# A change to a kernel

A Trainium2 kernel in raw Bass. Each change is traced through the code before it is run; then its result is given, and at the end why.

## The inputs

From the reference program:

~~~python
kernel_name = 'mk_gnn_preln_d4_gnn_r16_ca5f5a'
~~~

The reference program's inputs, by name, type and shape:

~~~text
x: float32 [6250, 128]
src: int32 [206250]
dst: int32 [206250]
edge_attr_10: float32 [206250, 10]
edge_weight: float32 [206250]
L0_gnn_weight: float32 [128, 128]
L0_gnn_bias: float32 [128]
L0_gnn_gamma: float32 [128]
L0_gnn_beta: float32 [128]
L1_gnn_Wq: float32 [128, 128]
L1_gnn_bq: float32 [128]
L1_gnn_Wk: float32 [128, 128]
L1_gnn_bk: float32 [128]
L1_gnn_Wv: float32 [128, 128]
L1_gnn_bv: float32 [128]
L1_gnn_We: float32 [128, 10]
L1_gnn_Wskip: float32 [128, 128]
L1_gnn_bskip: float32 [128]
L1_gnn_gamma: float32 [128]
L1_gnn_beta: float32 [128]
L2_gnn_W: float32 [128, 128]
L2_gnn_b: float32 [128]
L3_gnn_W: float32 [128, 128]
L3_gnn_W_self: float32 [128, 128]
~~~

## The kernel

This version passes the check below. Parts that the changes do not touch are left out, as marked.

~~~python
from contextlib import ExitStack
import concourse.bass as bass
from concourse import mybir
f32, bf16, i32, i16 = mybir.dt.float32, mybir.dt.bfloat16, mybir.dt.int32, mybir.dt.int16
ALU = mybir.AluOpType
ACT = mybir.ActivationFunctionType
AX = mybir.AxisListType
ENG = mybir.EngineType
P = 128
CH = 16
GR = 4
TABLES = 8
MASKED = 1.0e30
NOTHING = 1.0e29
LN_EPS = BN_EPS = 1e-5
def gnn_kernel(nc, x, src, dst, ea, ew, w0, b0, g0, be0, wq, bq, wk, bk, wv, bv, we, wskip, bskip,
               g1, be1, w2, b2, w3, wself, out):
    N, F = x.shape
    E = src.shape[0]
    ED = ea.shape[1]
    assert F == P
    W = (N + P - 1) // P
    NP = W * P
    T = (E + P - 1) // P
    PB = (T + W - 1 + P - 1) // P
    PC = PB * P
    NCH = PC // CH
    assert NCH % 2 == 0
    X1 = 1 + ED
    FX = F + X1
    SCALE = float(F) ** -0.5
    FAR = 1 << 13
    assert FAR >= NP + P
    FULL = N // P
    REST = N - FULL * P
    BLK = [(b, min(4, W - b)) for b in range(0, W, 4)]
    NB = len(BLK)
    QB = [(b, min(3, W - b)) for b in range(0, W, 3)]
    NQ = len(QB)
    def dram(name, shape, dt):
        return nc.dram_tensor(name, shape, dt).ap()
    src_t, dst_all = dram("src_tiles", [PC, P], i32), dram("dst_tiles", [PC + 1, P], i32)
    dst_t = dst_all[0:PC, :]
    ew_t, ea_t = dram("weight_tiles", [PC, P], f32), dram("attr_tiles", [PC, P * ED], f32)
    ea_p = dram("attr_pairs", [PC, P * ED], f32)
    src_p = dram("src_pairs", [PC, P], f32)
    loc_p = dram("local_dst_pairs", [PC, P], bf16)
    win_d = dram("window_of_pair", [PC, 1], i16)
    ew_pc = dram("weight_columns", [P, PC], f32)
    table = [dram(f"gather_table{l}", [NP, F], f32) for l in range(3)]
    sums = [dram(f"scattered_sums{k}", [NP + P, F], f32) for k in range(TABLES)]
    ctx = ExitStack()
    with ctx:
        def sb(name, shape, dt=f32):
            return ctx.enter_context(nc.sbuf_tensor(name, shape, dt))
        def sem(name):
            return ctx.enter_context(nc.semaphore(name))
        X = sb("X", [P, W, F])
        NH = max(W * F, CH * FX + CH * P + 8 * P + 2 * GR * P)
        NR1 = max((3 * W * FX + 1) // 2, 5 * CH * P, 5 * PC, 2 * TABLES * 4 * P)
        hflat = sb("H", [P, NH])[:, :]
        H = hflat[:, 0:W * F].rearrange("p (w f) -> p w f", f=F)
        HT = sb("HT", [P, max(NP, 2 * P * ED + PC, 2 * PC, 3 * CH * P)])[:, :]
        accflat = sb("ACC", [P, max(W * FX, 2 * PC)])[:, :]
        ACC = accflat[:, 0:W * FX].rearrange("p (w f) -> p w f", f=FX)
        r1 = sb("R1", [P, NR1])[:, :]
        R2 = sb("R2", [P, 2 * CH * P], f32)
        G = sb("G", [P, CH, FX])
        loc_c = sb("loc_c", [P, PC])
        idx_c = sb("idx_c", [P, PC], i32)
        win = sb("win", [1, PC], i16)
        idx_f = sb("idx_f", [P, 2, CH], i32)
        col_f = sb("col_f", [P, 2, 3, CH])
        aux_c = sb("aux_c", [P, PC])
# ... lines 75 to 78 left out
        row = sb("row", [P, 1])
        ident = sb("ident", [P, P])
        ident_b = sb("ident_b", [P, P], bf16)
        ones = sb("ones", [P, P])
        ones_b = sb("ones_b", [P, 1], bf16)
# ... lines 84 to 91 left out
        WT = sb("WT", [P, 4, P])
        C = sb("C", [P, FX])
        VX = sb("VX", [P, X1])
        VXT = sb("VXT", [X1, P])
        r2b = R2[:, :].bitcast(bf16)
        def pairs(ap):
            return ap.rearrange("p (b e) -> p b e", e=P)
# ... lines 99 to 118 left out
        number, count, total, start, order = (R2[:, P + 3 * W1 + k:P + 3 * W1 + k + 1] for k in range(5))
        at = P + 3 * W1 + 5
        attr_s = R2[:, at:at + CH * ED].rearrange("p (c a) -> p c a", a=ED)
        at += CH * ED
        place_s, src_s, dst_s = (R2[:, at + k * CH:at + (k + 1) * CH].bitcast(i32) for k in range(3))
        ew_s = R2[:, at + 3 * CH:at + 4 * CH]
        cmp_k = R2[:, 0:K1 * PB].rearrange("p (k b) -> p k b", b=PB)
        cmp_p = R2[:, 0:K1 * PB].rearrange("p (b k) -> p b k", k=K1)
        counts = r1[:, 0:PC]
        counts_t = pairs(r1[:, PC:2 * PC])
        selector = r1[:, 2 * PC:2 * PC + PB * W].rearrange("p (b w) -> p b w", w=W)
        onehot = R2[:, :].rearrange("p (u j n) -> p u j n", u=2, j=CH)
        onehot_b = r2b[:, 0:2 * CH * P].rearrange("p (u j n) -> p u j n", u=2, j=CH)
        G_plain = [G[:, :, :], r1[:, 0:CH * FX].rearrange("p (j f) -> p j f", f=FX)]
        Q3 = r1.bitcast(bf16)[:, 0:3 * W * FX].rearrange("p (t w f) -> p t w f", t=3, w=W)
        QT = accflat[:, 0:NP]
        member = r2b[:, 0:2 * CH * P].rearrange("p (u j e) -> p u j e", u=2, j=CH)
        penalty = r2b[:, 2 * CH * P:4 * CH * P].rearrange("p (u j e) -> p u j e", u=2, j=CH)
        G_att = [G[:, :, :], hflat[:, 0:CH * FX].rearrange("p (j f) -> p j f", f=FX)]
        at = CH * FX
        locrow = hflat[:, at:at + CH * P].bitcast(bf16).rearrange("p (u m) -> p u m", u=2)
        at += CH * P
        Eb = hflat[:, at:at + 2 * P].rearrange("p (j e) -> p j e", e=P)
        at += 2 * P
        ET = hflat[:, at:at + 4 * P].rearrange("p (j n) -> p j n", n=P)
        at += 4 * P
        masked = hflat[:, at:at + 2 * P].rearrange("p (j e) -> p j e", e=P)
        at += 2 * P
        ST = hflat[:, at:at + P].bitcast(bf16)[0:3 * GR, :].rearrange("r (g e) -> r g e", g=2)
        at += P
        pick = hflat[:, at:at + GR * P // 2].bitcast(bf16)[0:3 * GR, :].rearrange("r (j n) -> r j n", j=GR)
        at += GR * P // 2
        assert at <= NH
        winrow = R2[:, 0:PC // 2].bitcast(i16)
        qrem = R2[:, 0:6 * FX].rearrange("p (i f) -> p i f", f=FX)
        EXT = r1[0:X1, 0:NP]
        srcrow = r1[:, 0:2 * CH * P].rearrange("p (u m) -> p u m", u=2)
        same = r1[:, 2 * CH * P:4 * CH * P].rearrange("p (u j e) -> p u j e", u=2, j=CH)
        cmb = r1[:, 4 * CH * P:5 * CH * P].rearrange("p (j e) -> p j e", e=P)
        ysc = HT[:, 0:2 * CH * P].rearrange("p (u j f) -> p u j f", u=2, j=CH)
        earlier = HT[:, 2 * CH * P:3 * CH * P].rearrange("p (j e) -> p j e", e=P)
        blkbuf = r1[:, 0:2 * TABLES * 4 * P].rearrange("p (u k w f) -> p u k w f", u=2, k=TABLES, w=4)
        H3T = r1[:, 0:NP]
        AGT = hflat[:, 0:NP]
        unordered = sb("unordered", [P, 1], i32)
        dump = sb("dump", [P, 1])
        junk = sb("junk", [P, 2, FX])
        parts = sb("parts", [P, 2, 3 * GR], bf16)
        rem_s = sb("rem_s", [P, 2, GR])
        picks = sb("picks", [P, GR])
        lower = sb("lower", [P, P])
        psum = ctx.enter_context(nc.psum_tensor("psum", [P, 8, 512], f32))
        rows_ps = psum[0:3 * GR, 4, P:P + P // 2].bitcast(bf16)
        def bank4(b):
            return psum[:, b, :].rearrange("p (k f) -> p k f", f=P)
        def dep(s):
            return psum[:, s // 3, (s % 3) * FX:(s % 3 + 1) * FX]
        s_w = sem("weights_loaded")
        s_wt = sem("weights_transposed")
# ... lines 178 to 231 left out
        s_use = sem("rows_used")
# ... lines 233 to 256 left out
        s_dot = sem("score_ready")
# ... lines 258 to 260 left out
        s_slo = sem("scores_low_part")
        s_str = sem("score_parts_transposed")
# ... lines 263 to 266 left out
        s_exp = sem("exponentials_ready")
        s_c = sem("correction_ready")
        s_et = sem("exponentials_transposed")
        s_etc = sem("exponentials_copied")
        s_acc = sem("attention_added")
# ... lines 272 to 288 left out
        TAIL = T * P - E
        assert 0 < TAIL and 0 < REST
        fills = []
        for t, fill, m, end in ((src_t, zeros[:, :].bitcast(i32), 1, PC), (dst_all, far[:, :], 1, PC + 1),
                                (ew_t, zeros[:, :], 1, PC), (ea_t, zeros[:, :], ED, PC)):
            width = P * m
            for r0, r1_, c0 in [(T - 1, T, (P - TAIL) * m)] + [(r, min(r + P, end), 0) for r in range(T, end, P)]:
                for c in range(c0, width, P):
                    n = min(P, width - c)
                    fills.append((t[r0:r1_, c:c + n], fill[0:r1_ - r0, 0:n]))
        WEIGHTS = 16 * (7 + 1 + 9 + 3)
        PADS = 16 * (4 + len(fills))
        def load_windows(eng, first, n):
            return nc.values_load_multi_w_load_instructions(
                win[0:1, bass.ds(first, n)], engines=[eng], min_val=0, max_val=W - 1,
                skip_runtime_bounds_check_because="a count of at most W - 1 boundaries")[1]
        def load_flag(eng):
            return nc.values_load_multi_w_load_instructions(
                unordered[0:1, 0:1], engines=[eng], min_val=0, max_val=P,
                skip_runtime_bounds_check_because="a count of partitions")[1][0]
        LAST = 12
        TURNS = (PC - LAST - 33) // 32 + 1
        assert PC >= 64
        def there(i, k):
            return not isinstance(i, int) or 0 <= i + k < PC
        def peeled(i):
            return isinstance(i, int)
        def attention(eng, body):
            for k in range(-4, LAST):
                body(0, k)
            with eng.Fori(0, 32 * (TURNS - 1) + 1, 32) as i:
                for k in range(LAST, LAST + 32):
                    body(i, k)
            for k in range(LAST, PC + LAST - 32 * TURNS):
                body(32 * TURNS, k)
        def loop(eng, body, n, *args, first=0):
            with eng.Fori(first, n - 2 * CH + 1, 2 * CH) as i:
                for u in range(2):
                    body(i, u, *args)
        @block.sync
        def _(sp):
# ... lines 330 to 370 left out
            def load_attention(i, u):
                sp.wait_ge(s_mem, i + CH * u + CH)
                rows = loc_p[bass.ds(i + CH * u, CH), :].rearrange("(a j) e -> a (j e)", a=1)
                sp.dma_start(locrow[:, u, :], rows.broadcast_to([P, CH * P])).then_inc(s_lr[u], 2 * CH)
                sp.wait_ge(s_use, PC + i + CH * u + CH)
                sp.dma_start(G_att[u][:, :, F + 1:FX],
                             ea_p[bass.ds(i + CH * u, CH), :].rearrange("j (e a) -> e j a", a=ED)).then_inc(s_ea[u], 2 * CH)
            loop(sp, load_attention, PC)
            sp.wait_ge(s_acc, PC)
            sp.wait_ge(s_ewp, 16)
            sp.dma_start(aux_c[:, :], ew_pc).then_inc(s_aux, 16)
            sp.wait_ge(s_h, 3)
            def load_src_rows(i, u):
                sp.wait_ge(s_m2, i + CH * u + CH)
                rows = src_p[bass.ds(i + CH * u, CH), :].rearrange("(a j) e -> a (j e)", a=1)
                sp.dma_start(srcrow[:, u, :], rows.broadcast_to([P, CH * P])).then_inc(s_sr[u], 2 * CH)
            loop(sp, load_src_rows, PC)
            for k in range(TABLES):
# ... lines 389 to 403 left out
        def _(pool):
# ... lines 405 to 408 left out
            with pool.If(load_flag(ENG.Pool) > 0):
                pool.dma_start(ea_p, ea_t).then_inc(s_copy, 16)
                pool.wait_ge(s_copy, 16)
                with pool.Fori(0, PC - CH + 1, CH) as c:
                    linear_attr = ea_p.rearrange("r (e a) -> (r e) a", a=ED).rearrange("(p c) a -> p c a", p=P)
                    pool.dma_start(attr_s, linear_attr[:, bass.ds(c, CH), :]).then_inc(s_stage, CH)
                    for o, a in ((place_s, place), (src_s, src_l), (dst_s, dst_l), (ew_s, ew_l)):
                        nc.gpsimd.tensor_copy(o, a[:, bass.ds(c, CH)]).then_inc(s_take, CH // 4)
                    pool.wait_ge(s_stage, c + CH)
                    pool.wait_ge(s_take, c + CH)
# ... lines 419 to 430 left out
            for b in range(PB):
                tile = bass.IndirectOffsetOnAxis(ap=toff[:, b:b + 1], axis=0)
                for t, rows in ((dst_t, rows_dst.bitcast(i32)), (src_t, rows_src.bitcast(i32)), (ew_t, rows_ew)):
                    pool.indirect_dma_start(out=rows[:, b, :], out_offset=None, in_=t, in_offset=tile).then_inc(s_rows, 16)
            for b in range(PB):
                tile = bass.IndirectOffsetOnAxis(ap=toff[:, b:b + 1], axis=0)
# ... lines 437 to 440 left out
                pool.indirect_dma_start(out=rows_ea[:, b % 2, :], out_offset=None, in_=ea_t, in_offset=tile).then_inc(s_eag[b % 2], 16)
            def gather(i, u, rows, slots, base):
                if not isinstance(i, int):
                    for q in range(4):
                        pool.wait_ge(s_g[4 * u + q], 2 * base + 2 * i)
                pool.sem_inc(s_claim, 1)
                nc.gpsimd.tensor_copy(idx_f[:, u, :], idx_c[:, bass.ds(i + CH * u, CH)]).then_inc(s_idx, CH)
                for q in range(4):
                    pool.wait_ge(s_use, base + i + CH * u + 4 * q + 4)
                    if q == 0:
                        pool.wait_ge(s_idx, base + i + CH * u + CH)
# ... lines 452 to 464 left out
            def scatter(i, u):
                for j in range(CH):
                    if j == 0:
                        pool.wait_ge(s_ix2, i + CH * u + CH)
                    if j % 4 == 0:
                        pool.wait_ge(s_yc, i + CH * u + j + 4)
                    if u + j // TABLES > 0 or not isinstance(i, int):
                        pool.wait_ge(s_sc[j % TABLES], (i + CH * u) * (16 // TABLES) + 16 * (j // TABLES))
                    pool.sem_inc(s_clm2, 1)
                    node = bass.IndirectOffsetOnAxis(ap=idx_f[:, u, j:j + 1], axis=0)
                    pool.indirect_dma_start(out=sums[j % TABLES], out_offset=node, in_=ysc[:, u, j, :],
                                            in_offset=None, compute_op=ALU.add).then_inc(s_sc[j % TABLES], 16)
# ... lines 477 to 484 left out
        def _(v):
            steps = [0]
            def step(ins):
                steps[0] += 1
                ins.then_inc(s_d, 1)
                v.wait_ge(s_d, steps[0])
            def tt(o, a, b, op):
                return v.tensor_tensor(o, a, b, op)
            def ts(o, a, s1, s2, op0, op1=ALU.bypass):
                return v.tensor_scalar(o, a, s1, s2, op0, op1)
            def reduce(o, a, op=ALU.add):
                return v.tensor_reduce(out=o, in_=a, op=op, axis=AX.X)
# ... lines 497 to 533 left out
            def placing(base, k, m):
                n = [0]
                def do(ins):
                    n[0] += 1
                    ins.then_inc(s_vp, 1)
                    v.wait_ge(s_vp, base + k * m + n[0])
                return do
# ... lines 541 to 596 left out
            PG = (PB + 3) // 4
# ... lines 598 to 602 left out
            def degree_one_hots(i, u):
                v.wait_ge(s_dm, i + CH * u + CH)
                tt(onehot_b[:, u], loc_c[:, bass.ds(i + CH * u, CH)].unsqueeze(2).broadcast_to([P, CH, P]),
                   iota[:, :].unsqueeze(1).broadcast_to([P, CH, P]), ALU.is_equal).then_inc(s_oh, CH)
# ... lines 607 to 619 left out
            def plain_sums(i, u, base, oh_base):
                v.wait_ge(s_use, base + i + CH * u + CH)
                tt(onehot[:, u], loc_c[:, bass.ds(i + CH * u, CH)].unsqueeze(2).broadcast_to([P, CH, P]),
                   iota[:, :].unsqueeze(1).broadcast_to([P, CH, P]), ALU.is_equal).then_inc(s_oh, CH)
                for q in range(4):
                    w = load_windows(ENG.DVE, i + CH * u + 4 * q, 4)
                    v.wait_ge(s_use, 32 + base + i + CH * u + 4 * q + 4)
                    for j in range(4 * q, 4 * q + 4):
                        v.wait_ge(s_add, 16 + oh_base + i + CH * u + j)
                        rows = ACC[:, bass.ds(w[j - 4 * q], 1), 0:F].rearrange("p a f -> p (a f)")
                        tt(rows, rows, bank4(j // 4)[:, j % 4, :], ALU.add).then_inc(s_add, 1)
            step(v.memset(accflat[:, 0:W * FX], 0.0))
            v.sem_inc(s_add, 16)
# ... lines 633 to 672 left out
            for q, (w0_, n) in enumerate(QB):
                v.wait_ge(s_qh, q + 1)
                high = Q3[:, 0, w0_:w0_ + n, :]
                rem = qrem[:, 3 * (q % 2):3 * (q % 2) + n, :]
                step(tt(rem, psum[:, 4 + q % 2, 0:n * FX].rearrange("p (w f) -> p w f", f=FX), high, ALU.subtract))
                v.sem_inc(s_qs, 1)
                step(v.tensor_copy(Q3[:, 1, w0_:w0_ + n, :], rem))
                step(tt(Q3[:, 2, w0_:w0_ + n, :], rem, Q3[:, 1, w0_:w0_ + n, :], ALU.subtract))
            step(v.memset(accflat[:, 0:W * FX], 0.0))
            v.wait_ge(s_tab[1], 16)
            v.wait_ge(s_trc, 2 * NB)
            for u in range(2):
                step(v.memset(G_att[u][:, :, F:F + 1], 1.0))
            step(tt(picks[:, :], ident[:, 0:GR], ident[:, GR:2 * GR], ALU.add))
            step(tt(picks[:, :], picks[:, :], ident[:, 2 * GR:3 * GR], ALU.add))
            step(v.tensor_copy(pick, picks[0:3 * GR, :].unsqueeze(2).broadcast_to([3 * GR, GR, P])))
            v.sem_inc(s_att, 1)
            v.sem_inc(s_mem, 32)
            score, oldm, newm, corr = (att[:, k, :] for k in range(4))
            windows = [None]
            def attention_vector(i, k):
                p = i + k
                if (k + 4) % CH == 0 and there(i, k + 4):
                    u = ((k + 4) // CH) % 2
                    v.wait_ge(s_lr[u], p + 4 - CH * u + 2 * CH)
                    if there(i, k - 13):
                        v.wait_ge(s_min, p - 12)
                    ts(member[:, u], pairs(locrow[:, u, :]), row[:, 0:1], None, ALU.is_equal)
                    ts(penalty[:, u], pairs(locrow[:, u, :]), row[:, 0:1], MASKED, ALU.not_equal, ALU.mult)
                    v.tensor_copy(col_f[:, u, 0, :], aux_c[:, bass.ds(p + 4, CH)]).then_inc(s_mem, CH)
                if there(i, k):
                    v.wait_ge(s_qe, p + 1)
                if there(i, k - 9):
                    a, u = (k - 9) % CH, ((k - 9) // CH) % 2
                    if peeled(i):
                        v.wait_ge(s_row, p - 8)
                        if there(i, k - 11):
                            v.wait_ge(s_exp, p - 10)
                    v.wait_ge(s_min, p - 9)
                    if a == 0:
                        v.wait_ge(s_mem, 32 + p - 9 + CH)
                    v.tensor_tensor(oldm[:, a:a + 1], newm[:, (a - 1) % CH:(a - 1) % CH + 1],
                                    col_f[:, u, 0, a:a + 1], ALU.max).then_inc(s_nmo, 1)
                if there(i, k - 12):
                    if k % 4 == 0:
                        windows[0] = load_windows(ENG.DVE, p - 12, 4)
                    a = (k - 12) % CH
                    if peeled(i):
                        v.wait_ge(s_use, PC + 32 + p - 12 + 1)
                        v.wait_ge(s_acc, p - 12)
                    if there(i, k - 9):
                        v.wait_ge(s_nmo, p - 8)
                    rows = ACC[:, bass.ds(windows[0][k % 4], 1), :].rearrange("p a f -> p (a f)")
                    v.scalar_tensor_tensor(rows, rows, corr[:, a:a + 1], psum[:, 6 + k % 2, 0:FX], ALU.mult,
                                           ALU.add).then_inc(s_acc, 1)
                g = (k // GR - 1) % 2
                if k % GR == 1 and there(i, k - 2):
                    v.wait_ge(s_shi, p - 1)
                    s = (k - 1 - GR) % CH
                    tt(rem_s[:, g, :], score[:, s:s + GR], parts[:, g, 0:GR], ALU.subtract).then_inc(s_srem, GR)
                if k % GR == 2 and there(i, k - 3):
                    v.wait_ge(s_smid, p - 2)
                    tt(parts[:, g, 2 * GR:3 * GR], rem_s[:, g, :], parts[:, g, GR:2 * GR], ALU.subtract).then_inc(s_slo, GR)
                if there(i, k - 9):
                    a, u = (k - 9) % CH, ((k - 9) // CH) % 2
                    if not there(i, k - 12):
                        v.wait_ge(s_nmo, p - 8)
                    v.tensor_tensor_reduce(out=masked[:, (k - 9) % 2, :], in0=psum[:, 2 + (k - 9) % 2, 0:P],
                                           in1=penalty[:, u, a, :], scale=1.0, scalar=oldm[:, a:a + 1],
                                           op0=ALU.add, op1=ALU.min, accum_out=newm[:, a:a + 1]).then_inc(s_min, 1)
                if there(i, k):
                    s = k % 32
                    if s % 4 == 0:
                        v.wait_ge(s_g[s // 4], 2 * PC + 2 * (p - s) + 64)
                    if s % CH == 0:
                        v.wait_ge(s_ea[s // CH], p - s + 32)
                    v.tensor_tensor_reduce(out=junk[:, k % 2, :], in0=psum[:, k % 2, 0:FX],
                                           in1=G_att[s // CH][:, s % CH, :], scale=1.0, scalar=0.0, op0=ALU.mult,
                                           op1=ALU.add, accum_out=score[:, s % CH:s % CH + 1]).then_inc(s_dot, 1)
            attention(v, attention_vector)
            v.wait_ge(s_acc, PC)
            den = lns[:, 0, :]
            step(ts(den, ACC[:, :, F], 1.0e-37, None, ALU.max))
            step(v.reciprocal(den, den))
            step(tt(ACC, ACC, den.unsqueeze(2).broadcast_to([P, W, FX]), ALU.mult))
            v.sem_inc(s_agn, 1)
            batch_norm(1, 2, cols[:, 5:6])
# ... lines 760 to 764 left out
            def combine_vector(i, u):
                p0 = i + CH * u
                idx = idx_c[:, bass.ds(p0, CH)]
                locf, ewf, idf = (col_f[:, u, k, :] for k in range(3))
                v.wait_ge(s_cm, p0 + CH)
                v.tensor_copy(locf, loc_c[:, bass.ds(p0, CH)])
                v.tensor_copy(ewf, aux_c[:, bass.ds(p0, CH)])
                v.tensor_copy(idf, idx).then_inc(s_col, CH)
                v.wait_ge(s_sr[u], i + 2 * CH)
                v.wait_ge(s_col, p0 + CH)
                tt(same[:, u], pairs(srcrow[:, u, :]), idf.unsqueeze(2).broadcast_to([P, CH, P]), ALU.is_equal).then_inc(s_same, CH)
                for j in range(CH):
                    v.tensor_scalar(onehot[:, u, j, :], iota[:, :], locf[:, j:j + 1], ewf[:, j:j + 1],
                                    ALU.is_equal, ALU.mult).then_inc(s_m2, 1)
                v.wait_ge(s_same, p0 + CH)
                v.wait_ge(s_small, CH + 4 * p0)
                tt(earlier, same[:, u], lower[:, :].unsqueeze(1).broadcast_to([P, CH, P]), ALU.mult).then_inc(s_ear, CH)
                v.wait_ge(s_ear, p0 + CH)
                reduce(dup, earlier).then_inc(s_small, CH)
                v.wait_ge(s_small, 4 * p0 + 2 * CH)
                ts(dup, dup, 1.0, None, ALU.min).then_inc(s_small, CH)
                ts(tgt, idf, -1.0, dump[:, 0:1], ALU.mult, ALU.add).then_inc(s_small, CH)
                v.wait_ge(s_small, 4 * p0 + 4 * CH)
                tt(tgt, tgt, dup, ALU.mult).then_inc(s_small, CH)
                v.wait_ge(s_small, 4 * p0 + 5 * CH)
                v.wait_ge(s_clm2, p0 + 24)
# ... lines 791 to 793 left out
            def add_blocks(use):
                for b, (w0_, n) in enumerate(BLK):
                    v.wait_ge(s_mo, use * NB + b + 1)
                    o = X[:, w0_:w0_ + n, :]
                    tt(o, o, bank4(2 + b % 2)[:, 0:n, :], ALU.add).then_inc(s_moc, 1)
                v.wait_ge(s_moc, (use + 1) * NB)
# ... lines 800 to 808 left out
        def _(t):
            def mm(o, lhs_t, rhs, start=True, stop=True):
                return nc.tensor.matmul(o, lhs_t, rhs, start=start, stop=stop)
            t.wait_ge(s_w, WEIGHTS)
            t.wait_ge(s_const, 1)
            for k, m in enumerate((1, 2, 3, 4)):
                nc.tensor.transpose(bank4(6)[:, k, :], Wm[:, m, :], ident[:, :])
            nc.tensor.transpose(psum[0:X1, 5, 0:P], VX[:, :], ident[:, :]).then_inc(s_wt, 1)
            t.wait_ge(s_cmp, 1)
            mm(psum[:, 7, 0:1], ones[:, :], order).then_inc(s_cmps, 1)
            t.wait_ge(s_cw, 1)
            mm(psum[:, 7, 0:W1], upper, in_window, stop=False)
            mm(psum[:, 7, 0:W1], ones[:, :], before_window, start=False).then_inc(s_cws, 1)
            t.wait_ge(s_cntk, 1)
            mm(psum[:, 7, 0:K1], ones[:, :], cnt_k).then_inc(s_aps, 1)
            PG = (PB + 3) // 4
            t.wait_ge(s_loc, 1)
# ... lines 826 to 844 left out
            def count_degrees(i, u):
                t.wait_ge(s_oh, i + CH * u + CH)
                t.wait_ge(s_dmc, i + CH * u + CH)
                for j in range(CH):
                    mm(psum[:, u, j:j + 1], onehot_b[:, u, j, :], ones_b[:, :]).then_inc(s_dm, 1)
            loop(t, count_degrees, PC)
            t.wait_ge(s_dmc, 32 + PC)
# ... lines 852 to 862 left out
            def plain_products(i, u, base, add_base):
                t.wait_ge(s_oh, PC + add_base + i + CH * u + CH)
                for q in range(4):
                    t.wait_ge(s_g[4 * u + q], 2 * base + 2 * i + 64)
                    t.wait_ge(s_add, add_base + i + CH * u + 4 * q + 4)
                    for j in range(4 * q, 4 * q + 4):
                        mm(bank4(j // 4)[:, j % 4, :], onehot[:, u, j, :], G_plain[u][:, j, 0:F]).then_inc(s_use, 1)
            def transposes(use, view, rows=P):
                t.wait_ge(s_trc, use * NB)
                for b, (w0_, n) in enumerate(BLK):
                    if b >= 2:
                        t.wait_ge(s_trc, use * NB + b - 1)
                    for j in range(n):
                        last_ins = nc.tensor.transpose(bank4(b % 2)[0:rows, j, :], view(w0_ + j), ident[:, :])
                    last_ins.then_inc(s_tr, 1)
            def products(use, emit):
                t.wait_ge(s_moc, use * NB)
                for b, (w0_, n) in enumerate(BLK):
                    if b >= 2:
                        t.wait_ge(s_moc, use * NB + b - 1)
                    emit(2 + b % 2, w0_, n).then_inc(s_mo, 1)
            def transposes_back(l):
                t.wait_ge(s_bn, l + 1)
                for b, (w0_, n) in enumerate(BLK):
                    if b >= 2:
                        t.wait_ge(s_btc, l * NB + b - 1)
                    for j in range(n):
                        w = w0_ + j
                        m = min(P, N - w * P)
                        last_ins = nc.tensor.transpose(bank4(4 + b % 2)[0:m, j, :], HT[:, w * P:w * P + m], ident[:, :])
                    last_ins.then_inc(s_bt, 1)
            t.sem_inc(s_use, 32)
            loop(t, plain_products, PC, 0, 0)
            t.wait_ge(s_z, 1)
            transposes(0, lambda w: ACC[:, w, 0:F])
            t.wait_ge(s_trc, NB)
            products(0, lambda bank, w, n: mm(psum[:, bank, 0:n * P], Wm[:, 0, :], HT[:, w * P:(w + n) * P]))
            transposes_back(0)
            t.wait_ge(s_h, 2)
            t.wait_ge(s_btc, NB)
            transposes(1, lambda w: H[:, w, :])
            t.wait_ge(s_trc, 2 * NB)
            products(1, lambda bank, w, n: mm(psum[:, bank, 0:n * P], WT[:, 0, :], HT[:, w * P:(w + n) * P]))
            t.wait_ge(s_moc, 2 * NB)
            for q, (w0_, n) in enumerate(QB):
                if q >= 2:
                    t.wait_ge(s_qs, q - 1)
                for j in range(n):
                    last_ins = mm(psum[:, 4 + q % 2, j * FX:(j + 1) * FX], QT[:, (w0_ + j) * P:(w0_ + j + 1) * P], C[:, :])
                last_ins.then_inc(s_q, 1)
            t.wait_ge(s_att, 1)
            score = att[:, 0, :]
            windows = [None]
            def attention_tensor(i, k):
                p = i + k
                g = (k // GR) % 2
                if there(i, k - 10):
                    t.wait_ge(s_exp, p - 9)
                if there(i, k - 11):
                    s = (k - 11) % 32
                    t.wait_ge(s_etc, p - 10)
                    if peeled(i) and there(i, k - 13):
                        t.wait_ge(s_acc, p - 12)
                    mm(psum[:, 6 + (k - 11) % 2, 0:FX], ET[:, s % 4, :], G_att[s // CH][:, s % CH, :]).then_inc(s_use, 1)
                if k % GR == 3 and there(i, k - 4):
                    t.wait_ge(s_slo, p - 3)
                    if peeled(i) and there(i, k - 11):
                        t.wait_ge(s_etc, p - 10)
                    nc.tensor.transpose(rows_ps, parts[:, 1 - g, :], ident_b[:, :]).then_inc(s_str, GR)
                if k % GR == 0 and there(i, k - 8):
                    t.wait_ge(s_stc, p - 4)
                if there(i, k - 10):
                    if peeled(i) and there(i, k - 12):
                        t.wait_ge(s_etc, p - 11)
                    nc.tensor.transpose(psum[:, 4 + k % 2, 0:P], Eb[:, k % 2, :], ident[:, :]).then_inc(s_et, 1)
                if there(i, k - 8):
                    if peeled(i) and there(i, k - 10):
                        t.wait_ge(s_min, p - 9)
                    mm(psum[:, 2 + k % 2, 0:P], pick[:, k % GR, :], ST[:, g, :]).then_inc(s_row, 1)
                if there(i, k + 1):
                    s = (k + 1) % 32
                    if s % 4 == 0 or k == LAST:
                        windows[0] = load_windows(ENG.PE, p + 1 - s % 4, 4)
                    if s % CH == 0:
                        t.wait_ge(s_mem, 32 + p + 1 + CH)
                    if there(i, k - 1):
                        t.wait_ge(s_dot, p)
                    for part in range(3):
                        ins = mm(psum[:, (k + 1) % 2, 0:FX], member[:, s // CH, s % CH, :],
                                 Q3[:, part, bass.ds(windows[0][s % 4], 1), :].rearrange("p a f -> p (a f)"),
                                 start=part == 0, stop=part == 2)
                    ins.then_inc(s_qe, 1)
            attention(t, attention_tensor)
            t.wait_ge(s_agn, 1)
            transposes(2, lambda w: ACC[:, w, 0:F])
            transposes(3, lambda w: ACC[:, w, F:FX], rows=X1)
            t.wait_ge(s_trc, 4 * NB)
            def attention_out(bank, w, n):
                nodes = slice(w * P, (w + n) * P)
                o = psum[:, bank, 0:n * P]
                mm(o, WT[:, 1, :], AGT[:, nodes], stop=False)
                mm(o, VXT[:, :], EXT[:, nodes], start=False, stop=False)
                return mm(o, WT[:, 2, :], HT[:, nodes], start=False)
            products(2, attention_out)
            transposes_back(1)
            t.wait_ge(s_h, 3)
            t.wait_ge(s_btc, 2 * NB)
            t.sem_inc(s_cm, 32)
            t.sem_inc(s_y, 16)
            def combine_tensor(i, u):
                p0 = i + CH * u
                for q in range(4):
                    w = load_windows(ENG.PE, p0 + 4 * q, 4)
                    t.wait_ge(s_m2, 32 + p0 + 4 * q + 4)
                    t.wait_ge(s_cmc, p0 + 4 * q + 4)
                    for j in range(4 * q, 4 * q + 4):
                        mm(bank4(q)[:, j % 4, :], onehot[:, u, j, :], same[:, u, j, :]).then_inc(s_cm, 1)
                    t.wait_ge(s_cmc, 16 + p0 + 4 * q + 4)
                    for j in range(4 * q, 4 * q + 4):
                        mm(bank4(4 + q)[:, j % 4, :], cmb[:, j, :],
                           H[:, bass.ds(w[j - 4 * q], 1), :].rearrange("p a f -> p (a f)")).then_inc(s_y, 1)
            loop(t, combine_tensor, PC)
            t.wait_ge(s_trc, 4 * NB)
# ... lines 986 to 994 left out
            def scattered_out(bank, w, n):
                for j in range(n):
                    o = bank4(bank)[:, j, :]
                    mm(o, HT[:, (w + j) * P:(w + j + 1) * P], WT[:, 3, :], stop=False)
                    ins = mm(o, ones[0:1, :], b2row[:, :], start=False)
                return ins
# ... lines 1001 to 1006 left out
            def plain_out(bank, w, n):
                for j in range(n):
                    o = bank4(bank)[:, j, :]
                    mm(o, HT[:, (w + j) * P:(w + j + 1) * P], Wm[:, 5, :], stop=False)
                    ins = mm(o, H3T[:, (w + j) * P:(w + j + 1) * P], Wm[:, 6, :], start=False)
                return ins
            products(4, plain_out)
        @block.scalar
        def _(act):
            def activation(o, a, f, **kw):
                return nc.scalar.activation(o, a, f, **kw)
# ... lines 1018 to 1020 left out
            for o, m in ((C[:, F:F + 1], bk), (VX[:, 0:1], bv), (cols[:, 0:1], b0), (cols[:, 1:2], g0),
                         (cols[:, 2:3], be0), (cols[:, 3:4], bq), (cols[:, 4:5], bskip), (cols[:, 5:6], g1),
                         (cols[:, 6:7], be1)):
                act.dma_start(o, m.rearrange("(p a) -> p a", a=1)).then_inc(s_w, 16)
            act.dma_start(C[:, F + 1:FX], we).then_inc(s_w, 16)
            act.dma_start(VX[:, 1:X1], we).then_inc(s_w, 16)
            act.dma_start(b2row[:, :], b2.rearrange("(a n) -> a n", a=1)).then_inc(s_w, 16)
# ... lines 1028 to 1030 left out
            activation(VXT[:, :], psum[0:X1, 5, 0:P], ACT.Copy)
            activation(WT[:, :, :], bank4(6), ACT.Copy).then_inc(s_wtc, 1)
            def layer_norm(l):
                act.wait_ge(s_lnc, l + 1)
                activation(HT[:, 0:NP], hflat[:, 0:NP], ACT.Square).then_inc(s_lnq, 1)
                act.wait_ge(s_lnv, l + 1)
                activation(lns[:, 2, :], lns[:, 1, :], ACT.Sqrt).then_inc(s_lns, 1)
            layer_norm(0)
            PG = (PB + 3) // 4
            for a, o in ((0, loc_c[:, :]), (2, ew_cols)):
                for g in range(PG):
                    n = min(4, PB - 4 * g)
                    act.wait_ge(s_pt, a * PG + g + 1)
                    activation(o[:, 4 * g * P:(4 * g + n) * P], psum[:, (a * PG + g) % 8, 0:n * P], ACT.Copy).then_inc(s_pta, 1)
            act.sem_inc(s_dmc, 32)
            def copy_counts(i, u):
                act.wait_ge(s_dm, 32 + i + CH * u + CH)
                activation(counts[:, bass.ds(i + CH * u, CH)], psum[:, u, 0:CH], ACT.Copy).then_inc(s_dmc, CH)
            act.wait_ge(s_loc, 1)
            loop(act, copy_counts, PC)
            for g in range(PG):
                n = min(4, PB - 4 * g)
                act.wait_ge(s_ct, g + 1)
                activation(counts_t[:, 4 * g:4 * g + n, :], bank4(g % 4)[:, 0:n, :], ACT.Copy).then_inc(s_ctc, 1)
            act.wait_ge(s_dg, 1)
            activation(dinv[:, :], dinv[:, :], ACT.Sqrt).then_inc(s_dgr, 1)
            def copy_blocks(use, o, rows=P):
                for b, (w0_, n) in enumerate(BLK):
                    act.wait_ge(s_tr, use * NB + b + 1)
                    activation(o[:, w0_ * P:(w0_ + n) * P], psum[0:rows, b % 2, 0:n * P], ACT.Copy).then_inc(s_trc, 1)
            def use_products(use, o, func, bias, scale=1.0):
                for b, (w0_, n) in enumerate(BLK):
                    act.wait_ge(s_mo, use * NB + b + 1)
                    activation(o[:, w0_ * P:(w0_ + n) * P], psum[:, 2 + b % 2, 0:n * P], func, bias=bias, scale=scale).then_inc(s_moc, 1)
            def batch_norm(l, func, beta, scratch):
                act.wait_ge(s_bnc, l + 1)
                activation(scratch[:, 0:N], HT[:, 0:N], ACT.Square, accum_out=bns[:, 2:3]).then_inc(s_bnq, 1)
                act.wait_ge(s_bnv, l + 1)
                activation(bns[:, 3:4], bns[:, 3:4], ACT.Sqrt).then_inc(s_bns, 1)
                act.wait_ge(s_bna, l + 1)
                activation(HT[:, 0:N], HT[:, 0:N], func, bias=beta, scale=bns[:, 4:5]).then_inc(s_bn, 1)
            copy_blocks(0, HT)
            use_products(0, HT, ACT.Identity, cols[:, 0:1])
            batch_norm(0, ACT.Relu, cols[:, 2:3], hflat)
            layer_norm(1)
            copy_blocks(1, HT)
            use_products(1, QT, ACT.Identity, cols[:, 7:8], -SCALE)
            for q, (w0_, n) in enumerate(QB):
                act.wait_ge(s_q, q + 1)
                activation(Q3[:, 0, w0_:w0_ + n, :], psum[:, 4 + q % 2, 0:n * FX].rearrange("p (w f) -> p w f", f=FX),
                           ACT.Copy).then_inc(s_qh, 1)
            act.wait_ge(s_att, 1)
            score, oldm, newm, corr = (att[:, k, :] for k in range(4))
            def attention_scalar(i, k):
                p = i + k
                g = (k // GR - 1) % 2
                if k % GR == 0 and there(i, k - 1):
                    s = (k - GR) % CH
                    act.wait_ge(s_dot, p)
                    if there(i, k - 9):
                        act.wait_ge(s_str, p - 8)
                    activation(parts[:, g, 0:GR], score[:, s:s + GR], ACT.Copy).then_inc(s_shi, GR)
                if k % GR == 1 and there(i, k - 2):
                    act.wait_ge(s_srem, p - 1)
                    activation(parts[:, g, GR:2 * GR], rem_s[:, g, :], ACT.Copy).then_inc(s_smid, GR)
                if there(i, k - 9):
                    a = (k - 9) % CH
                    act.wait_ge(s_min, p - 8)
                    if peeled(i) and there(i, k - 11):
                        act.wait_ge(s_et, p - 10)
                    activation(Eb[:, (k - 9) % 2, :], masked[:, (k - 9) % 2, :], ACT.Exp,
                               bias=newm[:, a:a + 1], scale=-1.0).then_inc(s_exp, 1)
                    activation(corr[:, a:a + 1], oldm[:, a:a + 1], ACT.Exp, bias=newm[:, a:a + 1],
                               scale=-1.0).then_inc(s_c, 1)
                if k % GR == 3 and there(i, k - 4):
                    act.wait_ge(s_str, p - 3)
                    if there(i, k - 12):
                        act.wait_ge(s_row, p - 11)
                    activation(ST[:, 1 - (k // GR) % 2, :], rows_ps, ACT.Copy).then_inc(s_stc, GR)
                if there(i, k - 10):
                    act.wait_ge(s_et, p - 9)
                    if peeled(i) and there(i, k - 14):
                        act.wait_ge(s_use, PC + 32 + p - 13)
                    activation(ET[:, (k - 10) % 4, :], psum[:, 4 + k % 2, 0:P], ACT.Copy).then_inc(s_etc, 1)
            attention(act, attention_scalar)
            act.wait_ge(s_agn, 1)
            copy_blocks(2, AGT)
            copy_blocks(3, EXT, rows=X1)
            use_products(2, HT, ACT.Relu, cols[:, 4:5])
            batch_norm(1, ACT.Identity, cols[:, 6:7], AGT)
            layer_norm(2)
            act.wait_ge(s_h, 3)
            act.sem_inc(s_cmc, 16)
            def combine_scalar(i, u):
                p0 = i + CH * u
                for q in range(4):
                    act.wait_ge(s_cm, 32 + p0 + 4 * q + 4)
                    act.wait_ge(s_y, p0 + 4 * q + 4)
                    activation(cmb[:, 4 * q:4 * q + 4, :], bank4(q), ACT.Copy).then_inc(s_cmc, 4)
                    act.wait_ge(s_y, 16 + p0 + 4 * q + 4)
                    act.wait_ge(s_clm2, p0 + 4 * q + 12)
                    activation(ysc[:, u, 4 * q:4 * q + 4, :], bank4(4 + q), ACT.Copy).then_inc(s_yc, 4)
            loop(act, combine_scalar, PC)
            copy_blocks(4, HT)
# ... lines 1135 to 1137 left out
_INS = ["x", "src", "dst", "edge_attr_10", "edge_weight", "L0_gnn_weight", "L0_gnn_bias", "L0_gnn_gamma",
# ... lines 1139 to 1141 left out
def kernel(**inputs):
# ... lines 1143 to 1148 left out
    for name in _INS:
        a = _np.ascontiguousarray(inputs[name])
        arrays[f"in_{name}_dram"] = a
        args.append(nc.dram_tensor(f"in_{name}_dram", a.shape, _mybir.dt.from_np(a.dtype), kind="ExternalInput").ap())
    shape = inputs["x"].shape
    args.append(nc.dram_tensor("out_0_dram", shape, _mybir.dt.float32, kind="ExternalOutput").ap())
# ... lines 1155 to 1158 left out
~~~

## The check

Each version is built for the chip and then run in the instruction-level simulator with its race detector on. The run must end, and the outputs must be finite and agree with the reference within bounds. A version can fail by a data race, a semaphore race, a deadlock, NaN or inf, wrong values, a read of memory that it has not written, or a refusal by the build. The simulator fills memory that was never written with NaN and refuses most reads of bytes that still belong to an earlier tile.

## Change 1, to the kernel above

~~~diff
--- before.py
+++ after.py
@@ -56,7 +56,7 @@
         def sem(name):
             return ctx.enter_context(nc.semaphore(name))
         X = sb("X", [P, W, F])
-        NH = max(W * F, CH * FX + CH * P + 8 * P + 2 * GR * P)
+        NH = max(W * F, CH * FX + CH * P + 13 * P + GR * P // 2)
         NR1 = max((3 * W * FX + 1) // 2, 5 * CH * P, 5 * PC, 2 * TABLES * 4 * P)
         hflat = sb("H", [P, NH])[:, :]
         H = hflat[:, 0:W * F].rearrange("p (w f) -> p w f", f=F)
@@ -138,12 +138,12 @@
         at = CH * FX
         locrow = hflat[:, at:at + CH * P].bitcast(bf16).rearrange("p (u m) -> p u m", u=2)
         at += CH * P
-        Eb = hflat[:, at:at + 2 * P].rearrange("p (j e) -> p j e", e=P)
-        at += 2 * P
+        Eb = hflat[:, at:at + 4 * P].rearrange("p (j e) -> p j e", e=P)
+        at += 4 * P
         ET = hflat[:, at:at + 4 * P].rearrange("p (j n) -> p j n", n=P)
         at += 4 * P
-        masked = hflat[:, at:at + 2 * P].rearrange("p (j e) -> p j e", e=P)
-        at += 2 * P
+        masked = hflat[:, at:at + 4 * P].rearrange("p (j e) -> p j e", e=P)
+        at += 4 * P
         ST = hflat[:, at:at + P].bitcast(bf16)[0:3 * GR, :].rearrange("r (g e) -> r g e", g=2)
         at += P
         pick = hflat[:, at:at + GR * P // 2].bitcast(bf16)[0:3 * GR, :].rearrange("r (j n) -> r j n", j=GR)
@@ -306,7 +306,7 @@
             return nc.values_load_multi_w_load_instructions(
                 unordered[0:1, 0:1], engines=[eng], min_val=0, max_val=P,
                 skip_runtime_bounds_check_because="a count of partitions")[1][0]
-        LAST = 12
+        LAST = 13
         TURNS = (PC - LAST - 33) // 32 + 1
         assert PC >= 64
         def there(i, k):
@@ -706,24 +706,25 @@
                     a, u = (k - 9) % CH, ((k - 9) // CH) % 2
                     if peeled(i):
                         v.wait_ge(s_row, p - 8)
-                        if there(i, k - 11):
-                            v.wait_ge(s_exp, p - 10)
+                        if there(i, k - 13):
+                            v.wait_ge(s_exp, p - 12)
                     v.wait_ge(s_min, p - 9)
                     if a == 0:
                         v.wait_ge(s_mem, 32 + p - 9 + CH)
                     v.tensor_tensor(oldm[:, a:a + 1], newm[:, (a - 1) % CH:(a - 1) % CH + 1],
                                     col_f[:, u, 0, a:a + 1], ALU.max).then_inc(s_nmo, 1)
-                if there(i, k - 12):
-                    if k % 4 == 0:
-                        windows[0] = load_windows(ENG.DVE, p - 12, 4)
-                    a = (k - 12) % CH
+                if there(i, k - 13):
+                    if k % 4 == 1:
+                        windows[0] = load_windows(ENG.DVE, p - 13, 4)
+                    a = (k - 13) % CH
+                    v.wait_ge(s_use, PC + 32 + p - 12)
                     if peeled(i):
-                        v.wait_ge(s_use, PC + 32 + p - 12 + 1)
-                        v.wait_ge(s_acc, p - 12)
+                        v.wait_ge(s_acc, p - 13)
+                        v.wait_ge(s_c, p - 12)
                     if there(i, k - 9):
                         v.wait_ge(s_nmo, p - 8)
-                    rows = ACC[:, bass.ds(windows[0][k % 4], 1), :].rearrange("p a f -> p (a f)")
-                    v.scalar_tensor_tensor(rows, rows, corr[:, a:a + 1], psum[:, 6 + k % 2, 0:FX], ALU.mult,
+                    rows = ACC[:, bass.ds(windows[0][(k - 13) % 4], 1), :].rearrange("p a f -> p (a f)")
+                    v.scalar_tensor_tensor(rows, rows, corr[:, a:a + 1], psum[:, 6 + (k - 12) % 2, 0:FX], ALU.mult,
                                            ALU.add).then_inc(s_acc, 1)
                 g = (k // GR - 1) % 2
                 if k % GR == 1 and there(i, k - 2):
@@ -735,9 +736,9 @@
                     tt(parts[:, g, 2 * GR:3 * GR], rem_s[:, g, :], parts[:, g, GR:2 * GR], ALU.subtract).then_inc(s_slo, GR)
                 if there(i, k - 9):
                     a, u = (k - 9) % CH, ((k - 9) // CH) % 2
-                    if not there(i, k - 12):
+                    if not there(i, k - 13):
                         v.wait_ge(s_nmo, p - 8)
-                    v.tensor_tensor_reduce(out=masked[:, (k - 9) % 2, :], in0=psum[:, 2 + (k - 9) % 2, 0:P],
+                    v.tensor_tensor_reduce(out=masked[:, (k - 9) % 4, :], in0=psum[:, 2 + (k - 9) % 2, 0:P],
                                            in1=penalty[:, u, a, :], scale=1.0, scalar=oldm[:, a:a + 1],
                                            op0=ALU.add, op1=ALU.min, accum_out=newm[:, a:a + 1]).then_inc(s_min, 1)
                 if there(i, k):
@@ -916,25 +917,15 @@
             def attention_tensor(i, k):
                 p = i + k
                 g = (k // GR) % 2
-                if there(i, k - 10):
-                    t.wait_ge(s_exp, p - 9)
-                if there(i, k - 11):
-                    s = (k - 11) % 32
-                    t.wait_ge(s_etc, p - 10)
-                    if peeled(i) and there(i, k - 13):
-                        t.wait_ge(s_acc, p - 12)
-                    mm(psum[:, 6 + (k - 11) % 2, 0:FX], ET[:, s % 4, :], G_att[s // CH][:, s % CH, :]).then_inc(s_use, 1)
-                if k % GR == 3 and there(i, k - 4):
-                    t.wait_ge(s_slo, p - 3)
-                    if peeled(i) and there(i, k - 11):
-                        t.wait_ge(s_etc, p - 10)
-                    nc.tensor.transpose(rows_ps, parts[:, 1 - g, :], ident_b[:, :]).then_inc(s_str, GR)
                 if k % GR == 0 and there(i, k - 8):
                     t.wait_ge(s_stc, p - 4)
-                if there(i, k - 10):
-                    if peeled(i) and there(i, k - 12):
-                        t.wait_ge(s_etc, p - 11)
-                    nc.tensor.transpose(psum[:, 4 + k % 2, 0:P], Eb[:, k % 2, :], ident[:, :]).then_inc(s_et, 1)
+                if there(i, k - 11):
+                    t.wait_ge(s_exp, p - 10)
+                    if peeled(i) and there(i, k - 13):
+                        t.wait_ge(s_etc, p - 12)
+                    nc.tensor.transpose(psum[:, 4 + k % 2, 0:P], Eb[:, (k - 11) % 4, :], ident[:, :]).then_inc(s_et, 1)
+                if there(i, k - 1):
+                    t.wait_ge(s_dot, p)
                 if there(i, k - 8):
                     if peeled(i) and there(i, k - 10):
                         t.wait_ge(s_min, p - 9)
@@ -945,13 +936,22 @@
                         windows[0] = load_windows(ENG.PE, p + 1 - s % 4, 4)
                     if s % CH == 0:
                         t.wait_ge(s_mem, 32 + p + 1 + CH)
-                    if there(i, k - 1):
-                        t.wait_ge(s_dot, p)
                     for part in range(3):
                         ins = mm(psum[:, (k + 1) % 2, 0:FX], member[:, s // CH, s % CH, :],
                                  Q3[:, part, bass.ds(windows[0][s % 4], 1), :].rearrange("p a f -> p (a f)"),
                                  start=part == 0, stop=part == 2)
                     ins.then_inc(s_qe, 1)
+                if there(i, k - 12):
+                    s = (k - 12) % 32
+                    t.wait_ge(s_etc, p - 11)
+                    if peeled(i) and there(i, k - 14):
+                        t.wait_ge(s_acc, p - 13)
+                    mm(psum[:, 6 + k % 2, 0:FX], ET[:, s % 4, :], G_att[s // CH][:, s % CH, :]).then_inc(s_use, 1)
+                if k % GR == 3 and there(i, k - 4):
+                    t.wait_ge(s_slo, p - 3)
+                    if peeled(i) and there(i, k - 12):
+                        t.wait_ge(s_etc, p - 11)
+                    nc.tensor.transpose(rows_ps, parts[:, 1 - g, :], ident_b[:, :]).then_inc(s_str, GR)
             attention(t, attention_tensor)
             t.wait_ge(s_agn, 1)
             transposes(2, lambda w: ACC[:, w, 0:F])
@@ -1096,9 +1096,9 @@
                 if there(i, k - 9):
                     a = (k - 9) % CH
                     act.wait_ge(s_min, p - 8)
-                    if peeled(i) and there(i, k - 11):
-                        act.wait_ge(s_et, p - 10)
-                    activation(Eb[:, (k - 9) % 2, :], masked[:, (k - 9) % 2, :], ACT.Exp,
+                    if peeled(i) and there(i, k - 13):
+                        act.wait_ge(s_et, p - 12)
+                    activation(Eb[:, (k - 9) % 4, :], masked[:, (k - 9) % 4, :], ACT.Exp,
                                bias=newm[:, a:a + 1], scale=-1.0).then_inc(s_exp, 1)
                     activation(corr[:, a:a + 1], oldm[:, a:a + 1], ACT.Exp, bias=newm[:, a:a + 1],
                                scale=-1.0).then_inc(s_c, 1)
@@ -1107,11 +1107,11 @@
                     if there(i, k - 12):
                         act.wait_ge(s_row, p - 11)
                     activation(ST[:, 1 - (k // GR) % 2, :], rows_ps, ACT.Copy).then_inc(s_stc, GR)
-                if there(i, k - 10):
-                    act.wait_ge(s_et, p - 9)
-                    if peeled(i) and there(i, k - 14):
-                        act.wait_ge(s_use, PC + 32 + p - 13)
-                    activation(ET[:, (k - 10) % 4, :], psum[:, 4 + k % 2, 0:P], ACT.Copy).then_inc(s_etc, 1)
+                if there(i, k - 11):
+                    act.wait_ge(s_et, p - 10)
+                    if peeled(i) and there(i, k - 15):
+                        act.wait_ge(s_use, PC + 32 + p - 14)
+                    activation(ET[:, (k - 11) % 4, :], psum[:, 4 + k % 2, 0:P], ACT.Copy).then_inc(s_etc, 1)
             attention(act, attention_scalar)
             act.wait_ge(s_agn, 1)
             copy_blocks(2, AGT)
~~~

### Trace

1. The hunks, in order.
   - `NH`: the tail of the second `max` term changes from `8 * P + 2 * GR * P` to `13 * P + GR * P // 2`.
   - Views in `hflat`: `Eb` and `masked` go from 2 slots to 4, shifting `ET`, `ST` and `pick`.
   - `LAST` goes from 12 to 13, so the prefix, `Fori` body and tail of `attention` move by one.
   - DVE: the `masked` reuse wait becomes `s_exp, p - 12`. The accumulate moves from pair k-12 to k-13, with a new window load phase, an unconditional `s_use` wait, a new `s_c` wait and a new PSUM index. `masked` is indexed mod 4.
   - PE: the `Eb` transpose moves from k-10 to k-11 and the `s_dot` wait moves up. The `s_use` matmul moves from k-11 to k-12, and it and the `rows_ps` transpose now come last in the step.
   - ACT: `Eb` and `masked` are indexed mod 4, with wait `s_et, p - 12`. The `ET` copy moves from k-10 to k-11.

2. Does the layout fit? After `CH * FX` and `CH * P` come Eb 4P, ET 4P, masked 4P, ST P and pick GR*P/2, that is 13P + 2P. The new `NH` term gives exactly this, so `assert at <= NH` holds. The old term was 8P + 8P = 16P, so the buffer does not grow.

3. Do the trips still cover every pair? Take PC = 128: TURNS = (128-13-33)//32+1 = 3. The prefix is k = -4..12, the loop has i = 0, 32, 64 with k = 13..44, and the tail has i = 96 with k = 13..44. The last accumulate is p-13 = 140-13 = 127. Member chunks are built at k = -4 and 12, then at k = 28 and 44 in the loop; the last is p+4 = 64+44+4 = 112. At the tail's k = 28, p+4 is 128 and `there` stops it. All pairs are covered.

4. Are the window registers fresh at the loop entry? On PE, k = 13 has s = 14 and `k == LAST` loads from p+1-2, so index s%4 = 2 is right. On DVE, `if k % 4 == 1` is true at k = 13 and loads from p-13; the index `(k - 13) % 4` is 0. At the tail's end, k = 41 loads pairs 124..127. The windows hold.

5. Bank 4 is shared by `Eb` transposes at even k and `rows_ps` at k%4 == 3. At k%4 == 3 the preceding matmul waits `s_etc, p - 11`, so pair p-12, which was in bank 4, is already copied out. Pair p-11 goes to bank 5 in this step. At the next step `s_stc, p - 4` is waited before the transpose into bank 4. ACT reads `psum[:, 4 + k % 2]` for pair k-11, and PE wrote pair k-11 with the same k. This pair of accesses agrees and is ordered.

6. Which waits inside `Fori` are implied rather than written?
   - PE's `s_etc, p - 12` before the `Eb` transpose follows from the previous step's `s_etc, p - 11`.
   - PE's `s_min, p - 9` follows from `t.wait_ge(s_dot, p)`: DVE issues the reduce of pair p-10 before the score of pair p-1. The Trainium skill's TensorE page calls ACT and DVE strict FIFO.
   - DVE's `s_row, p - 8` follows from `s_qe, p + 1`. PE emits row p-9 before the query product of p in one step, and that page says matmuls complete in program order.
   - DVE's `masked` reuse and `corr` read follow from `s_use, PC + 32 + p - 12`: that matmul waited on the ET copy of pair p-13, which ACT issued after that pair's exponentials.
   - PE's `s_acc, p - 13` also follows from `s_dot, p`.
   
   For the slots these waits are meant to protect, the chains close.

7. Can the engines wait in a ring? PE step k needs DVE k-1 (`s_dot`, `s_slo`) and ACT k-1 or older (`s_exp`, `s_etc`, `s_stc`). DVE step k needs PE k-1 (`s_qe`, `s_row`, `s_use`) and older ACT work. ACT step k needs DVE k (`s_min`) and PE k (`s_str`, `s_et`). No edge returns to the same step, so no cycle appears in the printed waits.

8. Do the producer and consumer of banks 6 and 7 name the same bank for one pair? PE writes pair q at k = q+12 through `psum[:, 6 + k % 2, 0:FX]`, so the bank is 6 + q%2. DVE consumes pair q at k = q+13 through `psum[:, 6 + (k - 12) % 2, 0:FX]`, so the bank is 6 + (q+1)%2. The two disagree.
   - Pair 0: PE at k = 12 writes bank 6; DVE at k = 13 reads 6 + 1%2, bank 7.
   - Pair 1: PE at k = 13 writes bank 7; DVE at k = 14 reads bank 6.
   - A middle pair, 50: written in bank 6, read from bank 7.
   
   Before the change PE used 6 + (k-11)%2 for pair k-11 and DVE used 6 + k%2 for pair k-12. Both are 6 + q%2, so they agreed. The shift by one on DVE kept an even offset where an odd one is needed.

9. Is the wrong bank at least ordered against PE's writes? At DVE k = 13 the read of bank 7 waits for `s_use` = PC+33, which is pair 0, and for `s_nmo`, `s_c` and `s_acc` of older work. PE's write of pair 1 into bank 7 is at the end of PE step 13. It waits for `s_dot` 13 (DVE step 12), `s_exp` 3 and `s_etc` 2. `there(0, -1)` is false, so no `s_acc` wait applies, and nothing waits for DVE's step 13 accumulate. DVE has no wait for pair 1's matmul either. The read and the write of bank 7 are therefore unordered.

10. Does a later trip order them? At step k DVE reads the bank that PE's pair p-12 matmul of the same step is filling. PE's `s_dot, p` proves only DVE step k-1, and DVE's `s_use` proves only PE step k-1. The overlap recurs on every trip. The Trainium skill's PSUM page says a TensorE write and a VectorE access to one bank and quadrant at once raise a collision, and this is that pairing on all quadrants.

11. Further effects. If the read lands first, it takes the previous pair's product, or on the first trip older contents of bank 7. Whether columns 0:FX of bank 7 were all written earlier depends partly on omitted lines (setup users), so a NaN or unwritten read at pair 0 cannot be settled. Otherwise the attention sums are wrong.

12. Weighing. The unordered access to banks 6 and 7 is present in every step and follows from printed waits alone. Wrong values follow from the same index but would be met only at the final comparison. An unwritten read is possible but not shown. The forecast is a data race between DVE's `scalar_tensor_tensor` read of `psum[:, 6 + (k - 12) % 2, 0:FX]` and PE's matmul into `psum[:, 6 + k % 2, 0:FX]`, first at k = 13.

Verdict before the run: it fails with a data race (chance of passing: 3 in 100).

### Result

The version read memory that it had not written, or went out of bounds.

~~~text
RuntimeError: Attempt to read data for psum tensor psum (id: 1) accessed memory that's partially uninitialized
~~~

## Trying a fix

Step 8 found the fault, and step 11 named this effect: at `k` = 13 the DVE read of `psum[:, 6 + (k - 12) % 2, 0:FX]` takes bank 7, while pair 0's product is in bank 6. The message's partially uninitialized `psum` tensor fits that read. The read needs pair k-13's bank.

~~~diff
--- before.py
+++ after.py
@@ -725,5 +725,5 @@
                         v.wait_ge(s_nmo, p - 8)
                     rows = ACC[:, bass.ds(windows[0][(k - 13) % 4], 1), :].rearrange("p a f -> p (a f)")
-                    v.scalar_tensor_tensor(rows, rows, corr[:, a:a + 1], psum[:, 6 + (k - 12) % 2, 0:FX], ALU.mult,
+                    v.scalar_tensor_tensor(rows, rows, corr[:, a:a + 1], psum[:, 6 + (k - 13) % 2, 0:FX], ALU.mult,
                                            ALU.add).then_inc(s_acc, 1)
                 g = (k // GR - 1) % 2
~~~

Pair q is now written and read in bank 6 + q%2. `s_use` covers the read, and PE's next write there waits for `s_dot`, which DVE raises after the accumulate of pair q. The other moved slots, `Eb`, `ET`, `masked` and banks 4 and 5, agree by pair on both sides. No count or space changes. The remaining risk is an ordering inside `Fori` that is only implied, or a left-out line. Chance of passing: 90 in 100.

The patched version passed the check.

The pass confirms that the one-line change of bank index removes the reported read and shows no further fault in the check; the patched version was not run on a chip. The patch cures the fault and gives up nothing of the change. One forecast claim is too wide: "PE's next write there waits for `s_dot`". In the tail, once `there(i, k - 1)` fails, `t.wait_ge(s_acc, p - 13)` orders that write instead.

## Why change 1 failed

The rule that decides the case comes from the kernel's own double buffering: a wait for one pair's product does not cover the later write of the next pair into the other bank, so the bank index on the reading engine has to follow the pair and not the step. Before the change both engines' indices reduced to one bank per pair, and the wait for that pair's product, written as `s_use` in the peeled steps and implied by `s_qe` inside `Fori`, covered exactly the bank that DVE read.

A chip would be harmed: the code adds another pair's product or stale contents. Nothing orders the read against PE's write of the same bank, and the Trainium skill's PSUM page says such an overlap raises a collision and can return wrong data. On-chip behaviour: not run.

The trace in hindsight. Step 8 found the cause. Step 12 went wrong in ranking the race first. Step 11 was right that omitted lines leave the earlier writes of bank 7 open, but the printed lines already pointed towards the unwritten read. `bank4` splits a 512-column bank into four blocks of P, and FX exceeds P by `X1`, so columns 0:FX are covered only when more than the first block is written.

`plain_products` reaches banks 0 to 3 only, and the combine phase, which fills `bank4(4 + q)`, comes after attention. Before attention the printed writes to bank 7 are `0:1`, `0:W1` and `0:K1`. The transposition of tiles is left out; its printed reads take `0:n * P` of bank `(a * PG + g) % 8`, which is bank 7 only with enough tile groups. It is likely, then, that part of the range was unwritten.

The first read at k = 13 can meet unwritten columns on the schedule where DVE runs before pair 1's matmul, and a checker that stops at the read reports that first. Step 9's finding that nothing orders the two stands, but two of its details are false. Step `k` = 13 is the first step inside `Fori`, where `peeled(i)` is false, so DVE issues no `s_c` or `s_acc` wait there. For the same reason PE issues no `s_acc` wait; `there(i, k - 14)` would be true for the loop register. The patched version has neither fault: the read is of the awaited bank.

To carry over. When a consumer of a double-buffered PSUM bank moves by one pipeline step, recompute the bank for one pair on both the writing and the reading engine. If they disagree, also list who has written the wrong bank's columns before the first trip, since an unwritten read may be reported before a race.
